# A change to a kernel

A Trainium2 kernel in raw Bass for eight cores. Each change is traced through the code before it is run; then its result is given, and at the end why.

## The inputs

From the reference program:

~~~python
kernel_name = 'mk_conv_preact_d2_conv_nhwc256_b5a441'
_drawn_inputs = setup_inputs
def setup_inputs(seed: int = 0):
    np.random.seed(seed)
    _w = jnp.asarray
    def _rec_inputs():
        import jax
        import jax.numpy as jnp
        _gk = jax.random.key(seed)
        x = -8.268e-05 + 0.9999 * jax.random.normal(jax.random.fold_in(_gk, 1), (16, 112, 112, 256), jnp.float32)
        return x
    x = _rec_inputs()
    def _L0_conv_setup():
        import jax, jax.numpy as jnp
        import numpy as np
        @jax.custom_vjp
        def ste_sign(x):
            return jnp.where(x >= 0, jnp.ones((), x.dtype), -jnp.ones((), x.dtype))
        def _ste_fwd(x):
            return (ste_sign(x), x)
        def _ste_bwd(x, g):
            return (g * (jnp.abs(x) <= 1).astype(g.dtype),)
        ste_sign.defvjp(_ste_fwd, _ste_bwd)
        key = jax.random.key(seed)
        k1, k2 = jax.random.split(key)
        x = jax.random.normal(k1, (16, 112, 112, 256), dtype=jnp.float32)
        kernel = jax.random.normal(k2, (3, 3, 256, 1), dtype=jnp.float32) * 0.1
        return {'x': x, 'kernel': kernel}
    _L0_conv_all = _L0_conv_setup()
    _L0_conv_in = {k: v for k, v in _L0_conv_all.items() if k in ('kernel', )}
    del _L0_conv_all
    def _L1_conv_setup():
        import jax, jax.numpy as jnp
        import numpy as np
        @jax.custom_vjp
        def ste_sign(x):
            return jnp.where(x >= 0, jnp.ones((), x.dtype), -jnp.ones((), x.dtype))
        def _ste_fwd(x):
            return (ste_sign(x), x)
        def _ste_bwd(x, g):
            return (g * (jnp.abs(x) <= 1).astype(g.dtype),)
        ste_sign.defvjp(_ste_fwd, _ste_bwd)
        key = jax.random.key(seed)
        k1, k2 = jax.random.split(key)
        x = jax.random.normal(k1, (16, 112, 112, 256), dtype=jnp.float32)
        kernel = jax.random.normal(k2, (3, 3, 256, 1), dtype=jnp.float32) * 0.1
        return {'x': x, 'kernel': kernel}
    _L1_conv_all = _L1_conv_setup()
    _L1_conv_in = {k: v for k, v in _L1_conv_all.items() if k in ('kernel', )}
    del _L1_conv_all
    return {
        "x": x,
        "L0_conv_kernel": _L0_conv_in["kernel"],
        "L1_conv_kernel": _L1_conv_in["kernel"],
    }
def setup_inputs(seed=0):
    import zlib
    import numpy as np
    out = dict(_drawn_inputs(seed))
    spreads = {}
    factors = {}
    for name, (base, spread) in spreads.items():
        noise = np.random.default_rng([zlib.crc32(name.encode()), seed]).standard_normal(out[name].shape)
        drawn = base * np.exp(spread * noise) if base else spread * noise
        out[name] = jnp.asarray(drawn.astype(out[name].dtype))
    for name, factor in factors.items():
        out[name] = (out[name] * factor).astype(out[name].dtype)
    return out
~~~

## The kernel

This version passes the check below.

~~~python
from contextlib import ExitStack
import numpy as np
import concourse.bass as bass
from concourse import mybir
from concourse.bass_utils import run_bass_kernel_spmd
ALU = mybir.AluOpType
ACT = mybir.ActivationFunctionType
F32 = mybir.dt.float32
BF16 = mybir.dt.bfloat16
FP8 = mybir.dt.float8e4
U32 = mybir.dt.uint32
BYTE = mybir.dt.uint8
NCORES = 8
N, H, W, C = 16, 112, 112, 256
GROUP = 8
CC = C // NCORES
GROUPS = CC // GROUP
ITEMS = GROUPS * N
BLOCK = 4
BLOCKS = ITEMS // BLOCK
LAYERS = 2
TAPS = 3
M = 128
PITCH = H + 1
BAND_ROW = TAPS * PITCH
CHANNEL_BANDS = LAYERS * BAND_ROW
GAP = M - PITCH + 1
FIRST_BANDS = GROUP * CHANNEL_BANDS
OTHERS_AT = FIRST_BANDS + GAP
BANDS = CC * CHANNEL_BANDS + GAP
BAND_W = BANDS + GAP
ROW_W = M + BANDS + M
BAND_ROWS = CC * LAYERS
FIRST_ROWS = GROUP * LAYERS
COPIES = 28
BUFFERS = 7
SLOTS = 4
SLOT_PITCH = 128
MEAN1_AT = W
MEANS0_AT = W + 1
PAIR = 2
AHEAD = 3
HALF = GROUP // 2
SINGLE_BLOCKS = 3
SINGLE = SINGLE_BLOCKS * BLOCK
LEAD = 6
BEFORE_ROWS = 2
BEFORE_BANDS = 4
BEFORE_OTHERS = 8
GAIN_FROM = 3
BY_SCALAR = (1, 3)
COMPARE_LEAD = 3
WARM_UP = (40, 14, 4)
RING = 2
SUMS = 16
PAIRS = SUMS // PAIR
STORE_ITEMS = 2
HALVED = 2
CONSTANTS = 2 + 2 * LAYERS
DMA = 16
def sign_conv_kernel(nc, x, k, out):
    band_rows = nc.dram_tensor("band_rows", [COPIES, ROW_W], BYTE, kind="Internal").ap()
    with ExitStack() as ctx:
        def sb(name, shape, dt):
            return ctx.enter_context(nc.sbuf_tensor(name, shape, dt))
        def sem(name):
            return ctx.enter_context(nc.semaphore(name))
        blocks = sb("blocks", [H, BUFFERS, BLOCK, GROUP, W], F32)
        bands = sb("bands", [H + 1, BAND_W], FP8)
        signs = [sb(f"signs{layer}", [H + layer, RING, GROUP, W + 2], BF16) for layer in range(LAYERS)]
        unread = [sb(f"unread{layer}", [H, RING, GROUP, W], BF16) for layer in range(LAYERS)]
        pair_sums = sb("pair_sums", [H, PAIRS, 1 + PAIR], F32)
        other_totals = sb("other_totals", [H, SUMS], F32)
        means0 = sb("means0", [H, 2, PAIR], F32)
        conv_sums = sb("conv_sums", [H, SUMS], F32)
        compared = sb("compared", [H, GROUP, W], BF16)
        averager = sb("averager", [H, H], F32)
        idle = sb("idle", [H, M], BF16)
        taps = sb("taps", [BAND_ROWS, TAPS, TAPS], F32)
        tap_rows = sb("tap_rows", [BAND_ROWS, BAND_ROW + 1], FP8)
        zeros = sb("zeros", [COPIES, M], FP8)
        tap_sums = sb("tap_sums", [BAND_ROWS, 3, TAPS], F32)
        sum_rows = sb("sum_rows", [BAND_ROWS, BAND_ROW + 1], FP8)
        slots = ctx.enter_context(nc.psum_tensor("slots", [M, SLOTS, GROUP, SLOT_PITCH], F32))
        taps_loaded = sem("taps_loaded")
        idle_set = sem("idle_set")
        zeros_set = sem("zeros_set")
        taps_signed = sem("taps_signed")
        taps_placed = sem("taps_placed")
        tap_sums_ready = sem("tap_sums_ready")
        sum_rows_ready = sem("sum_rows_ready")
        first_rows_stored = sem("first_rows_stored")
        other_rows_stored = sem("other_rows_stored")
        first_bands = sem("first_bands")
        other_bands = sem("other_bands")
        sums_row = sem("sums_row")
        constants_set = sem("constants_set")
        first_loaded = [sem(f"first_loaded{i}") for i in range(SINGLE)]
        loaded = [sem(f"loaded{b}") for b in range(BUFFERS)]
        stored = [sem(f"stored{b}") for b in range(BUFFERS)]
        image_sum_ready = sem("image_sum_ready")
        conv_sum_ready = sem("conv_sum_ready")
        own_mean0_ready = sem("own_mean0_ready")
        means_ready = sem("means_ready")
        means0_taken = sem("means0_taken")
        sign_ready = [sem("sign0_ready"), sem("sign1_ready")]
        conv_ready = [sem("conv0_ready"), sem("conv1_ready")]
        added = sem("added")
        totals_ready = sem("totals_ready")
        compared_ready = sem("compared_ready")
        def item(i):
            b, j = divmod(i, BLOCK)
            return blocks[:, b % BUFFERS, j, :, :]
        def slot(i):
            return slots[0:H, i % SLOTS, :, 0:W]
        def carried(i):
            return (i + AHEAD) // PAIR if (i + AHEAD) % PAIR == 0 and i + AHEAD < ITEMS else None
        def taken(i):
            return i // PAIR - SLOTS // PAIR + 1
        def mean1_of(i):
            return slots[0:H, i % SLOTS, 0, MEAN1_AT:MEAN1_AT + 1]
        def carried_means0(i):
            return slots[0:H, i % SLOTS, 0, MEANS0_AT:MEANS0_AT + PAIR]
        def mean1_and_carried(i):
            return slots[0:H, i % SLOTS, 0, MEAN1_AT:MEANS0_AT + PAIR]
        def own_mean0(i):
            return slots[0:H, i % SLOTS, 0, MEANS0_AT:MEANS0_AT + 1]
        def mean0_of(i):
            return means0[:, i // PAIR % 2, i % PAIR:i % PAIR + 1]
        def by_scalar(i):
            return SINGLE <= i < ITEMS and i % BLOCK in BY_SCALAR
        def image_sum(i):
            return pair_sums[:, i // PAIR % PAIRS, 1 + i % PAIR:2 + i % PAIR]
        def conv_sum(i):
            return conv_sums[:, i % SUMS:i % SUMS + 1]
        def total_of(i):
            if carried(i) is not None:
                return pair_sums[:, carried(i) % PAIRS, 0:1]
            return other_totals[:, i % SUMS:i % SUMS + 1]
        def total_and_carried(i):
            return pair_sums[:, carried(i) % PAIRS, :]
        def sign_of(layer, i):
            return signs[layer][0:H, i % RING, :, 1:W + 1]
        def valid(i):
            return 0 <= i < ITEMS
        def store_items(b):
            return STORE_ITEMS if b + 1 < BLOCKS else 1
        def parts(i):
            return [slice(0, GROUP)] if i < ITEMS - HALVED else [slice(0, HALF), slice(HALF, GROUP)]
        def parts_before(i):
            return i + max(0, i - (ITEMS - HALVED))
        def store_rows(queue, first, end, at, signal):
            queue.dma_start(
                band_rows[:, M + at:M + at + (end - first) * BAND_ROW].rearrange("r (c t) -> c r t", c=end - first),
                tap_rows[first:end, 0:BAND_ROW].bitcast(BYTE).unsqueeze(1).broadcast_to([end - first, COPIES, BAND_ROW])
            ).then_inc(signal, DMA)
        def store_zeros(queue, at, count, signal):
            queue.dma_start(band_rows[:, at:at + count], zeros[:, 0:count].bitcast(BYTE)).then_inc(signal, DMA)
        def load_bands(queue, first, end, signal):
            for h in range(0, H, COPIES):
                src = bass.AP(band_rows.tensor, M + 1 - h + first, [[ROW_W - 1, COPIES], [1, end - first]])
                queue.dma_start(bands[h:h + COPIES, first:end].bitcast(BYTE), src).then_inc(signal, DMA)
        block = ctx.enter_context(nc.Block())
        @block.sync
        def _(sp):
            def load(b):
                if b >= BUFFERS:
                    sp.wait_ge(stored[b % BUFFERS], b // BUFFERS * (BLOCK // STORE_ITEMS) * DMA)
                sp.dma_start(blocks[:, b % BUFFERS, :, :, :], x[b]).then_inc(loaded[b % BUFFERS], DMA)
            def load_first(i):
                sp.dma_start(item(i), x[i // BLOCK, :, i % BLOCK, :, :]).then_inc(first_loaded[i], DMA)
            def store(i, items, channels):
                b, j = divmod(i, BLOCK)
                sp.dma_start(out[b, :, j:j + items, channels, :], blocks[:, b % BUFFERS, j:j + items, channels, :]
                             ).then_inc(stored[b % BUFFERS], DMA)
            def load_sums(first, end, at):
                end_at = at + (end - first) * BAND_ROW
                sp.dma_start(bands[H:H + 1, at:end_at].bitcast(BYTE).rearrange("p (c t) -> p c t", c=end - first),
                             sum_rows[first:end, 0:BAND_ROW].bitcast(BYTE)).then_inc(sums_row, DMA)
                sp.dma_start(bands[H:H + 1, end_at:end_at + GAP].bitcast(BYTE), zeros[0:1, 0:GAP].bitcast(BYTE)
                             ).then_inc(sums_row, DMA)
            for i in range(BEFORE_ROWS):
                load_first(i)
            sp.wait_ge(first_rows_stored, 3 * DMA)
            for i in range(BEFORE_ROWS, BEFORE_BANDS):
                load_first(i)
            sp.wait_ge(sum_rows_ready, 3)
            load_sums(0, FIRST_ROWS, 0)
            load_sums(FIRST_ROWS, BAND_ROWS, OTHERS_AT)
            sp.wait_ge(first_bands, H // COPIES * DMA)
            for i in range(BEFORE_BANDS, BEFORE_OTHERS):
                load_first(i)
            store_zeros(sp, ROW_W - M, M, other_rows_stored)
            store_rows(sp, FIRST_ROWS, BAND_ROWS, OTHERS_AT, other_rows_stored)
            for i in range(BEFORE_OTHERS, SINGLE):
                load_first(i)
            sp.wait_ge(other_rows_stored, 2 * DMA)
            load_bands(sp, OTHERS_AT, BAND_W, other_bands)
            for b in range(SINGLE_BLOCKS, BUFFERS):
                load(b)
            for b in range(BLOCKS):
                count = store_items(b)
                for i in range(b * BLOCK, (b + 1) * BLOCK, count):
                    for part, channels in enumerate(parts(i)):
                        sp.wait_ge(added, parts_before(i) + count + part)
                        store(i, count, channels)
                if b >= 1 and b - 1 + BUFFERS < BLOCKS:
                    load(b - 1 + BUFFERS)
            for b in range(BUFFERS):
                sp.wait_ge(stored[b], sum(len(parts(i)) for c in range(b, BLOCKS, BUFFERS)
                                          for i in range(c * BLOCK, (c + 1) * BLOCK, store_items(c))) * DMA)
        @block.gpsimd
        def _(pool):
            nc.gpsimd.memset(signs[1][96:H + 1, :, :, :], 1.0).then_inc(constants_set, 1)
            fills = [(signs[layer][0:H, :, :, edge:edge + 1], beside)
                     for layer, beside in enumerate((0.0, 0.5)) for edge in (0, W + 1)]
            fills += [(averager[:, :], 1.0 / (H * W * GROUP))]
            for count, (where, value) in enumerate(fills):
                pool.wait_ge(constants_set, count + 1)
                nc.gpsimd.memset(where, value).then_inc(constants_set, 1)
            for i in range(ITEMS):
                pool.wait_ge(conv_sum_ready, i + 1)
                if i >= SUMS:
                    pool.wait_ge(means_ready, i - SUMS + 1)
                nc.gpsimd.tensor_tensor(total_of(i), image_sum(i), conv_sum(i), ALU.subtract).then_inc(totals_ready, 1)
        @block.scalar
        def _(act):
            def sum_image(i):
                b, j = divmod(i, BLOCK)
                if i < SINGLE:
                    act.wait_ge(first_loaded[i], DMA)
                elif j == 0:
                    whole = sum(c % BUFFERS == b % BUFFERS for c in range(SINGLE_BLOCKS, b + 1))
                    act.wait_ge(loaded[b % BUFFERS], whole * DMA)
                if i >= SUMS:
                    act.wait_ge(means_ready, i - SUMS + 1)
                if i >= RING:
                    act.wait_ge(image_sum_ready, i - RING + 1)
                nc.scalar.activation(unread[0][:, i % RING, :, :], item(i), ACT.Copy,
                                     accum_out=image_sum(i)).then_inc(image_sum_ready, 1)
            def sum_conv(i):
                act.wait_ge(conv_ready[0], i + 1)
                if i >= SUMS:
                    act.wait_ge(means_ready, i - SUMS + 1)
                if i >= RING:
                    act.wait_ge(conv_sum_ready, i - RING + 1)
                nc.scalar.activation(unread[1][:, i % RING, :, :], slot(i), ACT.Copy,
                                     accum_out=conv_sum(i)).then_inc(conv_sum_ready, 1)
            def take_means(i):
                act.wait_ge(means_ready, i + 1)
                nc.scalar.copy(means0[:, carried(i) % 2, :], carried_means0(i)).then_inc(means0_taken, 1)
            def compare(i):
                act.wait_ge(means0_taken, taken(i))
                if any(map(by_scalar, range(i))):
                    act.wait_ge(sign_ready[0], max(filter(by_scalar, range(i))) + 1)
                nc.scalar.activation(compared[:, :, :], item(i), ACT.Sign, bias=mean0_of(i), scale=-1.0
                                     ).then_inc(compared_ready, 1)
            act.dma_start(taps[:, :, :], k.rearrange("c l a b -> (c l) a b")).then_inc(taps_loaded, DMA)
            act.wait_ge(zeros_set, 2)
            store_zeros(act, 0, M, first_rows_stored)
            store_zeros(act, M + FIRST_BANDS, GAP, first_rows_stored)
            act.wait_ge(taps_placed, TAPS)
            store_rows(act, 0, FIRST_ROWS, 0, first_rows_stored)
            sum_image(0)
            act.wait_ge(first_rows_stored, 3 * DMA)
            load_bands(act, 0, OTHERS_AT - 1, first_bands)
            summed = SLOTS
            for i in range(1, summed):
                sum_image(i)
            for i in range(ITEMS):
                if i >= 1 and carried(i - 1) is not None:
                    take_means(i - 1)
                sum_conv(i)
                end = min(summed + (1 if i < GAIN_FROM else 2), i + 1 + LEAD, ITEMS)
                for j in range(summed, end):
                    sum_image(j)
                summed = end
                if by_scalar(i + COMPARE_LEAD):
                    compare(i + COMPARE_LEAD)
        @block.vector
        def _(dve):
            nc.vector.memset(idle[:, :].bitcast(U32), 0).then_inc(idle_set, 1)
            nc.vector.memset(tap_rows[:, :].bitcast(U32), 0).then_inc(zeros_set, 1)
            nc.vector.memset(zeros[:, :].bitcast(U32), 0).then_inc(zeros_set, 1)
            dve.wait_ge(taps_loaded, DMA)
            nc.vector.tensor_scalar(taps[:, :, :], taps[:, :, :], 0.0, 0.5,
                                    ALU.is_ge, ALU.subtract).then_inc(taps_signed, 1)
            dve.wait_ge(taps_signed, 1)
            dve.wait_ge(zeros_set, 2)
            row = tap_rows[:, 0:BAND_ROW].rearrange("c (d t) -> c d t", d=TAPS)
            for dy in range(TAPS):
                nc.vector.tensor_scalar(row[:, :, TAPS - 1 - dy], taps[:, dy, :],
                                        -4.0, None, ALU.mult, saturate=False).then_inc(taps_placed, 1)
            upper, lower, whole = (tap_sums[:, s, :] for s in range(3))
            nc.vector.tensor_tensor(upper, taps[:, 0, :], taps[:, 1, :], ALU.add).then_inc(tap_sums_ready, 1)
            nc.vector.tensor_tensor(lower, taps[:, 1, :], taps[:, 2, :], ALU.add).then_inc(tap_sums_ready, 1)
            dve.wait_ge(tap_sums_ready, 2)
            nc.vector.tensor_tensor(whole, upper, taps[:, 2, :], ALU.add).then_inc(tap_sums_ready, 1)
            dve.wait_ge(tap_sums_ready, 3)
            sums = sum_rows[:, 0:BAND_ROW].rearrange("c (d t) -> c d t", d=TAPS)
            nc.vector.tensor_scalar(sums, whole.unsqueeze(2).broadcast_to([BAND_ROWS, TAPS, PITCH]),
                                    2.0, None, ALU.mult, saturate=False).then_inc(sum_rows_ready, 1)
            dve.wait_ge(sum_rows_ready, 1)
            nc.vector.tensor_scalar(sums[:, :, 0], lower, 2.0, None, ALU.mult,
                                    saturate=False).then_inc(sum_rows_ready, 1)
            nc.vector.tensor_scalar(sums[:, :, H - 1], upper, 2.0, None, ALU.mult,
                                    saturate=False).then_inc(sum_rows_ready, 1)
            dve.wait_ge(constants_set, CONSTANTS)
            def sign0(i):
                if i < SLOTS:
                    dve.wait_ge(own_mean0_ready, i + 1)
                else:
                    dve.wait_ge(means0_taken, taken(i))
                if i >= RING:
                    dve.wait_ge(conv_ready[0], i - RING + 1)
                if by_scalar(i):
                    dve.wait_ge(compared_ready, sum(map(by_scalar, range(i + 1))))
                    nc.vector.tensor_scalar(sign_of(0, i), compared[:, :, :], 0.0, 0.5,
                                            ALU.is_le, ALU.subtract).then_inc(sign_ready[0], 1)
                else:
                    mean = own_mean0(i) if i < SLOTS else mean0_of(i)
                    nc.vector.tensor_scalar(sign_of(0, i), item(i), mean, 0.5,
                                            ALU.is_ge, ALU.subtract).then_inc(sign_ready[0], 1)
            def bit1(i):
                dve.wait_ge(means_ready, i + 1)
                if i >= RING:
                    dve.wait_ge(conv_ready[1], i - RING + 1)
                nc.vector.scalar_tensor_tensor(sign_of(1, i), slot(i), mean1_of(i), item(i),
                                               ALU.add, ALU.is_le).then_inc(sign_ready[1], 1)
            def add(i):
                for part, channels in enumerate(parts(i)):
                    dve.wait_ge(conv_ready[1], parts_before(i) + 1 + part)
                    nc.vector.tensor_tensor(item(i)[:, channels, :], item(i)[:, channels, :], slot(i)[:, channels, :],
                                            ALU.subtract).then_inc(added, 1)
            for t in range(-1, ITEMS + 3):
                if valid(t + 1):
                    sign0(t + 1)
                if valid(t - 2):
                    bit1(t - 2)
                if valid(t - 3):
                    add(t - 3)
        @block.tensor
        def _(pe):
            def warm_up(count):
                for _ in range(count):
                    nc.tensor.matmul(slots[:, SLOTS - 1, 0, :], idle[:, :], idle[:, :], start=True, stop=True,
                                     skip_group_check=True)
            def bring_own_mean0(i):
                pe.wait_ge(image_sum_ready, i + 1)
                nc.tensor.matmul(own_mean0(i), averager[:, :], image_sum(i),
                                 start=True, stop=True, skip_group_check=True).then_inc(own_mean0_ready, 1)
            def means(i):
                pe.wait_ge(totals_ready, i + 1)
                if carried(i) is None:
                    where, what = mean1_of(i), total_of(i)
                else:
                    pe.wait_ge(image_sum_ready, (carried(i) + 1) * PAIR)
                    where, what = mean1_and_carried(i), total_and_carried(i)
                nc.tensor.matmul(where, averager[:, :], what,
                                 start=False, stop=True, skip_group_check=True).then_inc(means_ready, 1)
            def take_slot(i):
                if i >= SLOTS:
                    pe.wait_ge(added, i - SLOTS + 1)
            def conv(layer, i):
                g = i // N
                if i == 0:
                    pe.wait_ge(first_bands, H // COPIES * DMA)
                    if layer == 1:
                        pe.wait_ge(sums_row, 4 * DMA)
                elif i == N:
                    pe.wait_ge(other_bands, H // COPIES * DMA)
                pe.wait_ge(sign_ready[layer], i + 1)
                for c in range(GROUP):
                    for dx in range(TAPS):
                        at = (((g * GROUP + c) * LAYERS + layer) * TAPS + dx) * PITCH + (GAP if g else 0)
                        last = nc.tensor.matmul(
                            slots[:, i % SLOTS, c, 0:W], bands[0:H + layer, at:at + M],
                            signs[layer][:, i % RING, c, dx:dx + W],
                            start=(layer == 0 and c % HALF == 0 and dx == 0), stop=(layer == 1 and dx == TAPS - 1),
                            skip_group_check=True)
                    if layer == 1 and any(c + 1 == channels.stop for channels in parts(i)):
                        last.then_inc(conv_ready[1], 1)
                if layer == 0:
                    last.then_inc(conv_ready[0], 1)
            pe.wait_ge(idle_set, 1)
            warm_up(WARM_UP[0])
            pe.wait_ge(constants_set, CONSTANTS)
            for i in range(len(WARM_UP) - 1):
                bring_own_mean0(i)
                warm_up(WARM_UP[i + 1])
            for t in range(ITEMS + 3):
                if valid(t - 3):
                    conv(1, t - 3)
                if valid(t):
                    take_slot(t)
                    conv(0, t)
                if t + 2 < SLOTS:
                    bring_own_mean0(t + 2)
                if valid(t - 1):
                    means(t - 1)
def build_program():
    nc = bass.Bass("TRN2", target_bir_lowering=False)
    x = nc.dram_tensor("x", [BLOCKS, H, BLOCK, GROUP, W], F32, kind="ExternalInput").ap()
    k = nc.dram_tensor("k", [CC, LAYERS, TAPS, TAPS], F32, kind="ExternalInput").ap()
    out = nc.dram_tensor("out", [BLOCKS, H, BLOCK, GROUP, W], F32, kind="ExternalOutput").ap()
    sign_conv_kernel(nc, x, k, out)
    return nc
def kernel(x, L0_conv_kernel, L1_conv_kernel):
    x = np.asarray(x).reshape(N // BLOCK, BLOCK, H, W, NCORES, GROUPS, GROUP).transpose(4, 5, 0, 2, 1, 6, 3)
    x = np.ascontiguousarray(x).reshape(NCORES, BLOCKS, H, BLOCK, GROUP, W)
    k = np.stack([np.asarray(a).reshape(TAPS, TAPS, C).transpose(2, 0, 1)
                  for a in (L0_conv_kernel, L1_conv_kernel)], axis=1)
    in_maps = [{"x": x[c], "k": np.ascontiguousarray(k[c * CC:(c + 1) * CC])} for c in range(NCORES)]
    res = run_bass_kernel_spmd(build_program(), in_maps, core_ids=list(range(NCORES)))
    out = np.stack([res.results[c]["out"] for c in range(NCORES)])
    out = out.reshape(NCORES, GROUPS, N // BLOCK, H, BLOCK, GROUP, W).transpose(2, 4, 3, 6, 0, 1, 5)
    return np.ascontiguousarray(out).reshape(N, H, W, C)
~~~

## The check

Each version is built for the chip and then run in the instruction-level simulator with its race detector on. The run must end, and the outputs must be finite and agree with the reference within bounds. A version can fail by a data race, a semaphore race, a deadlock, NaN or inf, wrong values, a read of memory that it has not written, or a refusal by the build. The simulator fills memory that was never written with NaN and refuses most reads of bytes that still belong to an earlier tile. The race detector takes semaphore waits and drains, with what follows from them, as order. Queue order serves between TensorE's matmuls and transposes, except in the row-tile case below; on another engine it does not order a compute instruction's write after an earlier compute instruction's read, whatever the distance. It also counts as data races, when nothing orders them, two engines on one PSUM bank and 32-partition quadrant, reads included; two matmuls from different row tiles of one tiling mode into one bank and quadrant; and two Pool instructions in which different Q7 cores both read or both write the same 16 partitions, the cores being counted from each operand's start partition. A wait on an engine's compute instruction covers its earlier compute instructions. Most reads of SBUF or PSUM bytes last written under another tensor's name are refused, padding included.

## Change 1, to the kernel above

~~~diff
--- before.py
+++ after.py
@@ -34,29 +34,27 @@
 FIRST_ROWS = GROUP * LAYERS
 COPIES = 28
 BUFFERS = 7
-SLOTS = 4
-SLOT_PITCH = 128
-MEAN1_AT = W
-MEANS0_AT = W + 1
 PAIR = 2
-AHEAD = 3
-HALF = GROUP // 2
+PAIRS = ITEMS // PAIR
+BLOCK_PAIRS = BLOCK // PAIR
+SLOTS = 2
+SLOT_PITCH = 256
+MEAN1_AT = PAIR * W
+MEANS0_AT = MEAN1_AT + PAIR
+HALVES = 2
+HALF = GROUP // HALVES
+BANK_CHANNELS = 512 // SLOT_PITCH
 SINGLE_BLOCKS = 3
 SINGLE = SINGLE_BLOCKS * BLOCK
-LEAD = 6
+LEAD = 4
 BEFORE_ROWS = 2
 BEFORE_BANDS = 4
 BEFORE_OTHERS = 8
-GAIN_FROM = 3
-BY_SCALAR = (1, 3)
-COMPARE_LEAD = 3
 WARM_UP = (40, 14, 4)
 RING = 2
-SUMS = 16
-PAIRS = SUMS // PAIR
-STORE_ITEMS = 2
-HALVED = 2
-CONSTANTS = 2 + 2 * LAYERS
+SUMS = 8
+HALVED = 1
+CONSTANTS = 7
 DMA = 16
 def sign_conv_kernel(nc, x, k, out):
     band_rows = nc.dram_tensor("band_rows", [COPIES, ROW_W], BYTE, kind="Internal").ap()
@@ -67,12 +65,11 @@
             return ctx.enter_context(nc.semaphore(name))
         blocks = sb("blocks", [H, BUFFERS, BLOCK, GROUP, W], F32)
         bands = sb("bands", [H + 1, BAND_W], FP8)
-        signs = [sb(f"signs{layer}", [H + layer, RING, GROUP, W + 2], BF16) for layer in range(LAYERS)]
+        signs = [sb(f"signs{layer}", [H + 1, RING, GROUP, PAIR, W + 2], BF16) for layer in range(LAYERS)]
         unread = [sb(f"unread{layer}", [H, RING, GROUP, W], BF16) for layer in range(LAYERS)]
-        pair_sums = sb("pair_sums", [H, PAIRS, 1 + PAIR], F32)
-        other_totals = sb("other_totals", [H, SUMS], F32)
-        means0 = sb("means0", [H, 2, PAIR], F32)
-        conv_sums = sb("conv_sums", [H, SUMS], F32)
+        pair_sums = sb("pair_sums", [H, SUMS, 2 * PAIR], F32)
+        means = sb("means", [H, SLOTS, 2 * PAIR], F32)
+        conv_sums = sb("conv_sums", [H, SUMS, PAIR], F32)
         compared = sb("compared", [H, GROUP, W], BF16)
         averager = sb("averager", [H, H], F32)
         idle = sb("idle", [H, M], BF16)
@@ -93,7 +90,8 @@
         other_rows_stored = sem("other_rows_stored")
         first_bands = sem("first_bands")
         other_bands = sem("other_bands")
-        sums_row = sem("sums_row")
+        first_sums = sem("first_sums")
+        other_sums = sem("other_sums")
         constants_set = sem("constants_set")
         first_loaded = [sem(f"first_loaded{i}") for i in range(SINGLE)]
         loaded = [sem(f"loaded{b}") for b in range(BUFFERS)]
@@ -101,54 +99,47 @@
         image_sum_ready = sem("image_sum_ready")
         conv_sum_ready = sem("conv_sum_ready")
         own_mean0_ready = sem("own_mean0_ready")
+        totals_ready = sem("totals_ready")
         means_ready = sem("means_ready")
-        means0_taken = sem("means0_taken")
-        sign_ready = [sem("sign0_ready"), sem("sign1_ready")]
-        conv_ready = [sem("conv0_ready"), sem("conv1_ready")]
+        means_taken = sem("means_taken")
+        compared_ready = sem("compared_ready")
+        sign0_ready = sem("sign0_ready")
+        conv0_ready = sem("conv0_ready")
+        sign1_ready = sem("sign1_ready")
+        conv1_ready = sem("conv1_ready")
         added = sem("added")
-        totals_ready = sem("totals_ready")
-        compared_ready = sem("compared_ready")
+        def pair(p):
+            b, q = divmod(p, BLOCK_PAIRS)
+            return blocks[:, b % BUFFERS, q * PAIR:(q + 1) * PAIR, :, :]
         def item(i):
-            b, j = divmod(i, BLOCK)
-            return blocks[:, b % BUFFERS, j, :, :]
-        def slot(i):
-            return slots[0:H, i % SLOTS, :, 0:W]
-        def carried(i):
-            return (i + AHEAD) // PAIR if (i + AHEAD) % PAIR == 0 and i + AHEAD < ITEMS else None
-        def taken(i):
-            return i // PAIR - SLOTS // PAIR + 1
+            return pair(i // PAIR)[:, i % PAIR, :, :]
+        def channels_of(half):
+            return slice(half * HALF, (half + 1) * HALF)
+        def slot_of(i):
+            j = i % PAIR
+            return slots[0:H, i // PAIR % SLOTS, :, j * W:(j + 1) * W]
+        def means1_and_carried(p):
+            return slots[0:H, p % SLOTS, 0, MEAN1_AT:MEANS0_AT + PAIR]
+        def means1(p):
+            return slots[0:H, p % SLOTS, 0, MEAN1_AT:MEANS0_AT]
         def mean1_of(i):
-            return slots[0:H, i % SLOTS, 0, MEAN1_AT:MEAN1_AT + 1]
-        def carried_means0(i):
-            return slots[0:H, i % SLOTS, 0, MEANS0_AT:MEANS0_AT + PAIR]
-        def mean1_and_carried(i):
-            return slots[0:H, i % SLOTS, 0, MEAN1_AT:MEANS0_AT + PAIR]
-        def own_mean0(i):
-            return slots[0:H, i % SLOTS, 0, MEANS0_AT:MEANS0_AT + 1]
+            return means[:, i // PAIR % SLOTS, i % PAIR:i % PAIR + 1]
         def mean0_of(i):
-            return means0[:, i // PAIR % 2, i % PAIR:i % PAIR + 1]
+            if i < SLOTS * PAIR:
+                return slots[0:H, i // PAIR, i % PAIR * BANK_CHANNELS, MEANS0_AT:MEANS0_AT + 1]
+            return means[:, i // PAIR % SLOTS, PAIR + i % PAIR:PAIR + i % PAIR + 1]
+        def image_sums(p):
+            return pair_sums[:, (p - SLOTS) % SUMS, PAIR:2 * PAIR]
+        def image_sum(i):
+            return image_sums(i // PAIR)[:, i % PAIR:i % PAIR + 1]
         def by_scalar(i):
-            return SINGLE <= i < ITEMS and i % BLOCK in BY_SCALAR
-        def image_sum(i):
-            return pair_sums[:, i // PAIR % PAIRS, 1 + i % PAIR:2 + i % PAIR]
-        def conv_sum(i):
-            return conv_sums[:, i % SUMS:i % SUMS + 1]
-        def total_of(i):
-            if carried(i) is not None:
-                return pair_sums[:, carried(i) % PAIRS, 0:1]
-            return other_totals[:, i % SUMS:i % SUMS + 1]
-        def total_and_carried(i):
-            return pair_sums[:, carried(i) % PAIRS, :]
-        def sign_of(layer, i):
-            return signs[layer][0:H, i % RING, :, 1:W + 1]
-        def valid(i):
-            return 0 <= i < ITEMS
-        def store_items(b):
-            return STORE_ITEMS if b + 1 < BLOCKS else 1
-        def parts(i):
-            return [slice(0, GROUP)] if i < ITEMS - HALVED else [slice(0, HALF), slice(HALF, GROUP)]
-        def parts_before(i):
-            return i + max(0, i - (ITEMS - HALVED))
+            return SLOTS * PAIR <= i < ITEMS and i % PAIR == 1
+        def scalar_signs(i):
+            return sum(map(by_scalar, range(i)))
+        def sign_of(layer, i, channels):
+            return signs[layer][0:H, i // PAIR % RING, channels, i % PAIR, 1:W + 1]
+        def halved(p):
+            return p >= PAIRS - HALVED
         def store_rows(queue, first, end, at, signal):
             queue.dma_start(
                 band_rows[:, M + at:M + at + (end - first) * BAND_ROW].rearrange("r (c t) -> c r t", c=end - first),
@@ -160,36 +151,35 @@
             for h in range(0, H, COPIES):
                 src = bass.AP(band_rows.tensor, M + 1 - h + first, [[ROW_W - 1, COPIES], [1, end - first]])
                 queue.dma_start(bands[h:h + COPIES, first:end].bitcast(BYTE), src).then_inc(signal, DMA)
+        def load_sums(queue, first, end, at, signal):
+            end_at = at + (end - first) * BAND_ROW
+            queue.dma_start(bands[H:H + 1, at:end_at].bitcast(BYTE).rearrange("p (c t) -> p c t", c=end - first),
+                            sum_rows[first:end, 0:BAND_ROW].bitcast(BYTE)).then_inc(signal, DMA)
+            queue.dma_start(bands[H:H + 1, end_at:end_at + GAP].bitcast(BYTE), zeros[0:1, 0:GAP].bitcast(BYTE)
+                            ).then_inc(signal, DMA)
         block = ctx.enter_context(nc.Block())
         @block.sync
         def _(sp):
             def load(b):
                 if b >= BUFFERS:
-                    sp.wait_ge(stored[b % BUFFERS], b // BUFFERS * (BLOCK // STORE_ITEMS) * DMA)
+                    sp.wait_ge(stored[b % BUFFERS], b // BUFFERS * BLOCK_PAIRS * DMA)
                 sp.dma_start(blocks[:, b % BUFFERS, :, :, :], x[b]).then_inc(loaded[b % BUFFERS], DMA)
             def load_first(i):
                 sp.dma_start(item(i), x[i // BLOCK, :, i % BLOCK, :, :]).then_inc(first_loaded[i], DMA)
-            def store(i, items, channels):
-                b, j = divmod(i, BLOCK)
-                sp.dma_start(out[b, :, j:j + items, channels, :], blocks[:, b % BUFFERS, j:j + items, channels, :]
+            def store(p, channels):
+                b, q = divmod(p, BLOCK_PAIRS)
+                sp.dma_start(out[b, :, q * PAIR:(q + 1) * PAIR, channels, :], pair(p)[:, :, channels, :]
                              ).then_inc(stored[b % BUFFERS], DMA)
-            def load_sums(first, end, at):
-                end_at = at + (end - first) * BAND_ROW
-                sp.dma_start(bands[H:H + 1, at:end_at].bitcast(BYTE).rearrange("p (c t) -> p c t", c=end - first),
-                             sum_rows[first:end, 0:BAND_ROW].bitcast(BYTE)).then_inc(sums_row, DMA)
-                sp.dma_start(bands[H:H + 1, end_at:end_at + GAP].bitcast(BYTE), zeros[0:1, 0:GAP].bitcast(BYTE)
-                             ).then_inc(sums_row, DMA)
             for i in range(BEFORE_ROWS):
                 load_first(i)
             sp.wait_ge(first_rows_stored, 3 * DMA)
             for i in range(BEFORE_ROWS, BEFORE_BANDS):
                 load_first(i)
-            sp.wait_ge(sum_rows_ready, 3)
-            load_sums(0, FIRST_ROWS, 0)
-            load_sums(FIRST_ROWS, BAND_ROWS, OTHERS_AT)
             sp.wait_ge(first_bands, H // COPIES * DMA)
             for i in range(BEFORE_BANDS, BEFORE_OTHERS):
                 load_first(i)
+            sp.wait_ge(sum_rows_ready, 3)
+            load_sums(sp, FIRST_ROWS, BAND_ROWS, OTHERS_AT, other_sums)
             store_zeros(sp, ROW_W - M, M, other_rows_stored)
             store_rows(sp, FIRST_ROWS, BAND_ROWS, OTHERS_AT, other_rows_stored)
             for i in range(BEFORE_OTHERS, SINGLE):
@@ -198,31 +188,35 @@
             load_bands(sp, OTHERS_AT, BAND_W, other_bands)
             for b in range(SINGLE_BLOCKS, BUFFERS):
                 load(b)
-            for b in range(BLOCKS):
-                count = store_items(b)
-                for i in range(b * BLOCK, (b + 1) * BLOCK, count):
-                    for part, channels in enumerate(parts(i)):
-                        sp.wait_ge(added, parts_before(i) + count + part)
-                        store(i, count, channels)
-                if b >= 1 and b - 1 + BUFFERS < BLOCKS:
+            for p in range(PAIRS):
+                if halved(p):
+                    for half in range(HALVES):
+                        sp.wait_ge(added, HALVES * p + half + 1)
+                        store(p, channels_of(half))
+                else:
+                    sp.wait_ge(added, HALVES * (p + 1))
+                    store(p, slice(0, GROUP))
+                b, q = divmod(p, BLOCK_PAIRS)
+                if q == BLOCK_PAIRS - 1 and b >= 1 and b - 1 + BUFFERS < BLOCKS:
                     load(b - 1 + BUFFERS)
             for b in range(BUFFERS):
-                sp.wait_ge(stored[b], sum(len(parts(i)) for c in range(b, BLOCKS, BUFFERS)
-                                          for i in range(c * BLOCK, (c + 1) * BLOCK, store_items(c))) * DMA)
+                sp.wait_ge(stored[b], sum(HALVES if halved(p) else 1 for p in range(PAIRS)
+                                          if p // BLOCK_PAIRS % BUFFERS == b) * DMA)
         @block.gpsimd
         def _(pool):
-            nc.gpsimd.memset(signs[1][96:H + 1, :, :, :], 1.0).then_inc(constants_set, 1)
-            fills = [(signs[layer][0:H, :, :, edge:edge + 1], beside)
-                     for layer, beside in enumerate((0.0, 0.5)) for edge in (0, W + 1)]
-            fills += [(averager[:, :], 1.0 / (H * W * GROUP))]
-            for count, (where, value) in enumerate(fills):
-                pool.wait_ge(constants_set, count + 1)
-                nc.gpsimd.memset(where, value).then_inc(constants_set, 1)
-            for i in range(ITEMS):
-                pool.wait_ge(conv_sum_ready, i + 1)
-                if i >= SUMS:
-                    pool.wait_ge(means_ready, i - SUMS + 1)
-                nc.gpsimd.tensor_tensor(total_of(i), image_sum(i), conv_sum(i), ALU.subtract).then_inc(totals_ready, 1)
+            nc.gpsimd.memset(signs[0][96:H + 1, :, :, :, :], -1.0).then_inc(constants_set, 1)
+            nc.gpsimd.memset(signs[1][96:H + 1, :, :, :, :], 1.0).then_inc(constants_set, 1)
+            pool.wait_ge(constants_set, 2)
+            for layer, beside in enumerate((-0.5, 0.5)):
+                for edge in (0, W + 1):
+                    nc.gpsimd.memset(signs[layer][0:H, :, :, :, edge:edge + 1], beside).then_inc(constants_set, 1)
+            nc.gpsimd.memset(averager[:, :], 1.0 / (H * W * GROUP)).then_inc(constants_set, 1)
+            for p in range(PAIRS):
+                pool.wait_ge(conv_sum_ready, PAIR * (p + 1))
+                if p >= SUMS:
+                    pool.wait_ge(means_ready, p - SUMS + 1)
+                nc.gpsimd.tensor_tensor(pair_sums[:, p % SUMS, 0:PAIR], image_sums(p), conv_sums[:, p % SUMS, :],
+                                        ALU.subtract).then_inc(totals_ready, 1)
         @block.scalar
         def _(act):
             def sum_image(i):
@@ -232,27 +226,25 @@
                 elif j == 0:
                     whole = sum(c % BUFFERS == b % BUFFERS for c in range(SINGLE_BLOCKS, b + 1))
                     act.wait_ge(loaded[b % BUFFERS], whole * DMA)
-                if i >= SUMS:
-                    act.wait_ge(means_ready, i - SUMS + 1)
+                if i // PAIR >= SUMS:
+                    act.wait_ge(totals_ready, i // PAIR - SUMS + 1)
                 if i >= RING:
                     act.wait_ge(image_sum_ready, i - RING + 1)
                 nc.scalar.activation(unread[0][:, i % RING, :, :], item(i), ACT.Copy,
                                      accum_out=image_sum(i)).then_inc(image_sum_ready, 1)
             def sum_conv(i):
-                act.wait_ge(conv_ready[0], i + 1)
-                if i >= SUMS:
-                    act.wait_ge(means_ready, i - SUMS + 1)
+                p = i // PAIR
+                act.wait_ge(conv0_ready, p + 1)
+                if p >= SUMS:
+                    act.wait_ge(totals_ready, p - SUMS + 1)
                 if i >= RING:
                     act.wait_ge(conv_sum_ready, i - RING + 1)
-                nc.scalar.activation(unread[1][:, i % RING, :, :], slot(i), ACT.Copy,
-                                     accum_out=conv_sum(i)).then_inc(conv_sum_ready, 1)
-            def take_means(i):
-                act.wait_ge(means_ready, i + 1)
-                nc.scalar.copy(means0[:, carried(i) % 2, :], carried_means0(i)).then_inc(means0_taken, 1)
+                nc.scalar.activation(unread[1][:, i % RING, :, :], slot_of(i), ACT.Copy,
+                                     accum_out=conv_sums[:, p % SUMS, i % PAIR:i % PAIR + 1]).then_inc(conv_sum_ready, 1)
             def compare(i):
-                act.wait_ge(means0_taken, taken(i))
-                if any(map(by_scalar, range(i))):
-                    act.wait_ge(sign_ready[0], max(filter(by_scalar, range(i))) + 1)
+                act.wait_ge(means_taken, i // PAIR - SLOTS + 1)
+                if scalar_signs(i):
+                    act.wait_ge(sign0_ready, max(filter(by_scalar, range(i))) + 1)
                 nc.scalar.activation(compared[:, :, :], item(i), ACT.Sign, bias=mean0_of(i), scale=-1.0
                                      ).then_inc(compared_ready, 1)
             act.dma_start(taps[:, :, :], k.rearrange("c l a b -> (c l) a b")).then_inc(taps_loaded, DMA)
@@ -264,19 +256,22 @@
             sum_image(0)
             act.wait_ge(first_rows_stored, 3 * DMA)
             load_bands(act, 0, OTHERS_AT - 1, first_bands)
-            summed = SLOTS
+            act.wait_ge(sum_rows_ready, 3)
+            load_sums(act, 0, FIRST_ROWS, 0, first_sums)
+            summed = SLOTS * PAIR
             for i in range(1, summed):
                 sum_image(i)
-            for i in range(ITEMS):
-                if i >= 1 and carried(i - 1) is not None:
-                    take_means(i - 1)
-                sum_conv(i)
-                end = min(summed + (1 if i < GAIN_FROM else 2), i + 1 + LEAD, ITEMS)
-                for j in range(summed, end):
-                    sum_image(j)
+            for p in range(PAIRS):
+                for j in range(PAIR):
+                    sum_conv(p * PAIR + j)
+                end = min(summed + 2 * PAIR, (p + 1 + LEAD) * PAIR, ITEMS)
+                for i in range(summed, end):
+                    sum_image(i)
                 summed = end
-                if by_scalar(i + COMPARE_LEAD):
-                    compare(i + COMPARE_LEAD)
+                if p + SLOTS < PAIRS:
+                    for i in range((p + SLOTS) * PAIR, (p + SLOTS + 1) * PAIR):
+                        if by_scalar(i):
+                            compare(i)
         @block.vector
         def _(dve):
             nc.vector.memset(idle[:, :].bitcast(U32), 0).then_inc(idle_set, 1)
@@ -307,97 +302,115 @@
                                     saturate=False).then_inc(sum_rows_ready, 1)
             dve.wait_ge(constants_set, CONSTANTS)
             def sign0(i):
-                if i < SLOTS:
-                    dve.wait_ge(own_mean0_ready, i + 1)
+                p = i // PAIR
+                if p >= RING:
+                    dve.wait_ge(conv0_ready, p - RING + 1)
+                if by_scalar(i):
+                    dve.wait_ge(compared_ready, scalar_signs(i + 1))
+                    nc.vector.tensor_scalar(sign_of(0, i, slice(0, GROUP)), compared[:, :, :], 0.0, 1.0,
+                                            ALU.is_le, ALU.subtract).then_inc(sign0_ready, 1)
                 else:
-                    dve.wait_ge(means0_taken, taken(i))
-                if i >= RING:
-                    dve.wait_ge(conv_ready[0], i - RING + 1)
-                if by_scalar(i):
-                    dve.wait_ge(compared_ready, sum(map(by_scalar, range(i + 1))))
-                    nc.vector.tensor_scalar(sign_of(0, i), compared[:, :, :], 0.0, 0.5,
-                                            ALU.is_le, ALU.subtract).then_inc(sign_ready[0], 1)
-                else:
-                    mean = own_mean0(i) if i < SLOTS else mean0_of(i)
-                    nc.vector.tensor_scalar(sign_of(0, i), item(i), mean, 0.5,
-                                            ALU.is_ge, ALU.subtract).then_inc(sign_ready[0], 1)
-            def bit1(i):
-                dve.wait_ge(means_ready, i + 1)
-                if i >= RING:
-                    dve.wait_ge(conv_ready[1], i - RING + 1)
-                nc.vector.scalar_tensor_tensor(sign_of(1, i), slot(i), mean1_of(i), item(i),
-                                               ALU.add, ALU.is_le).then_inc(sign_ready[1], 1)
-            def add(i):
-                for part, channels in enumerate(parts(i)):
-                    dve.wait_ge(conv_ready[1], parts_before(i) + 1 + part)
-                    nc.vector.tensor_tensor(item(i)[:, channels, :], item(i)[:, channels, :], slot(i)[:, channels, :],
-                                            ALU.subtract).then_inc(added, 1)
-            for t in range(-1, ITEMS + 3):
-                if valid(t + 1):
-                    sign0(t + 1)
-                if valid(t - 2):
-                    bit1(t - 2)
-                if valid(t - 3):
-                    add(t - 3)
+                    if p < SLOTS:
+                        dve.wait_ge(own_mean0_ready, i + 1)
+                    else:
+                        dve.wait_ge(means_taken, p - SLOTS + 1)
+                    nc.vector.tensor_scalar(sign_of(0, i, slice(0, GROUP)), item(i), mean0_of(i), 1.0,
+                                            ALU.is_ge, ALU.subtract).then_inc(sign0_ready, 1)
+            def take_means(p):
+                dve.wait_ge(means_ready, p + 1)
+                taken, brought = means[:, p % SLOTS, :], means1_and_carried(p)
+                if p + SLOTS >= PAIRS:
+                    taken, brought = means[:, p % SLOTS, 0:PAIR], means1(p)
+                nc.vector.tensor_copy(taken, brought).then_inc(means_taken, 1)
+            def bit1(p, half):
+                if p >= RING:
+                    dve.wait_ge(conv1_ready, HALVES * (p - RING + 1))
+                channels = channels_of(half)
+                for i in range(p * PAIR, (p + 1) * PAIR):
+                    nc.vector.scalar_tensor_tensor(sign_of(1, i, channels), slot_of(i)[:, channels, :], mean1_of(i),
+                                                   item(i)[:, channels, :], ALU.add, ALU.is_le).then_inc(sign1_ready, 1)
+            def add(p, half):
+                dve.wait_ge(conv1_ready, HALVES * p + half + 1)
+                channels = channels_of(half)
+                where = pair(p)[:, :, channels, :]
+                taken = slots[0:H, p % SLOTS, channels, 0:PAIR * W].rearrange("h c (j w) -> h j c w", j=PAIR)
+                nc.vector.tensor_tensor(where, where, taken, ALU.subtract).then_inc(added, 1)
+            for i in range(SLOTS * PAIR):
+                sign0(i)
+            for p in range(PAIRS):
+                take_means(p)
+                dve.wait_ge(means_taken, p + 1)
+                for half in range(HALVES):
+                    bit1(p, half)
+                if p + SLOTS < PAIRS:
+                    for i in range((p + SLOTS) * PAIR, (p + SLOTS + 1) * PAIR):
+                        sign0(i)
+                for half in range(HALVES):
+                    add(p, half)
         @block.tensor
         def _(pe):
             def warm_up(count):
                 for _ in range(count):
-                    nc.tensor.matmul(slots[:, SLOTS - 1, 0, :], idle[:, :], idle[:, :], start=True, stop=True,
+                    nc.tensor.matmul(slots[:, SLOTS - 1, GROUP - 1, 0:M], idle[:, :], idle[:, :], start=True, stop=True,
                                      skip_group_check=True)
             def bring_own_mean0(i):
                 pe.wait_ge(image_sum_ready, i + 1)
-                nc.tensor.matmul(own_mean0(i), averager[:, :], image_sum(i),
+                nc.tensor.matmul(mean0_of(i), averager[:, :], image_sum(i),
                                  start=True, stop=True, skip_group_check=True).then_inc(own_mean0_ready, 1)
-            def means(i):
-                pe.wait_ge(totals_ready, i + 1)
-                if carried(i) is None:
-                    where, what = mean1_of(i), total_of(i)
+            def means(p):
+                pe.wait_ge(totals_ready, p + 1)
+                if p + SLOTS < PAIRS:
+                    pe.wait_ge(image_sum_ready, (p + SLOTS + 1) * PAIR)
+                    where, what = means1_and_carried(p), pair_sums[:, p % SUMS, :]
                 else:
-                    pe.wait_ge(image_sum_ready, (carried(i) + 1) * PAIR)
-                    where, what = mean1_and_carried(i), total_and_carried(i)
+                    where, what = means1(p), pair_sums[:, p % SUMS, 0:PAIR]
                 nc.tensor.matmul(where, averager[:, :], what,
                                  start=False, stop=True, skip_group_check=True).then_inc(means_ready, 1)
-            def take_slot(i):
-                if i >= SLOTS:
-                    pe.wait_ge(added, i - SLOTS + 1)
-            def conv(layer, i):
-                g = i // N
-                if i == 0:
-                    pe.wait_ge(first_bands, H // COPIES * DMA)
+            def conv(layer, p):
+                g = p * PAIR // N
+                if layer == 0:
+                    if p == 0:
+                        pe.wait_ge(first_bands, H // COPIES * DMA)
+                        pe.wait_ge(first_sums, 2 * DMA)
+                    elif p * PAIR == N:
+                        pe.wait_ge(other_bands, H // COPIES * DMA)
+                        pe.wait_ge(other_sums, 2 * DMA)
+                    pe.wait_ge(sign0_ready, (p + 1) * PAIR)
+                for half in range(HALVES):
                     if layer == 1:
-                        pe.wait_ge(sums_row, 4 * DMA)
-                elif i == N:
-                    pe.wait_ge(other_bands, H // COPIES * DMA)
-                pe.wait_ge(sign_ready[layer], i + 1)
-                for c in range(GROUP):
-                    for dx in range(TAPS):
-                        at = (((g * GROUP + c) * LAYERS + layer) * TAPS + dx) * PITCH + (GAP if g else 0)
-                        last = nc.tensor.matmul(
-                            slots[:, i % SLOTS, c, 0:W], bands[0:H + layer, at:at + M],
-                            signs[layer][:, i % RING, c, dx:dx + W],
-                            start=(layer == 0 and c % HALF == 0 and dx == 0), stop=(layer == 1 and dx == TAPS - 1),
-                            skip_group_check=True)
-                    if layer == 1 and any(c + 1 == channels.stop for channels in parts(i)):
-                        last.then_inc(conv_ready[1], 1)
+                        pe.wait_ge(sign1_ready, (HALVES * p + half + 1) * PAIR)
+                    elif p >= SLOTS:
+                        pe.wait_ge(added, HALVES * (p - SLOTS) + half + 1)
+                    for c in range(half * HALF, (half + 1) * HALF):
+                        for dx in range(TAPS):
+                            at = (((g * GROUP + c) * LAYERS + layer) * TAPS + dx) * PITCH + (GAP if g else 0)
+                            last = nc.tensor.matmul(
+                                slots[:, p % SLOTS, c, 0:PAIR * W], bands[:, at:at + M],
+                                signs[layer][:, p % RING, c, :, dx:dx + W],
+                                start=(layer == 0 and c % BANK_CHANNELS == 0 and dx == 0),
+                                stop=(layer == 1 and dx == TAPS - 1), skip_group_check=True)
+                    if layer == 1:
+                        last.then_inc(conv1_ready, 1)
                 if layer == 0:
-                    last.then_inc(conv_ready[0], 1)
+                    last.then_inc(conv0_ready, 1)
             pe.wait_ge(idle_set, 1)
             warm_up(WARM_UP[0])
             pe.wait_ge(constants_set, CONSTANTS)
-            for i in range(len(WARM_UP) - 1):
-                bring_own_mean0(i)
-                warm_up(WARM_UP[i + 1])
-            for t in range(ITEMS + 3):
-                if valid(t - 3):
-                    conv(1, t - 3)
-                if valid(t):
-                    take_slot(t)
-                    conv(0, t)
-                if t + 2 < SLOTS:
-                    bring_own_mean0(t + 2)
-                if valid(t - 1):
-                    means(t - 1)
+            bring_own_mean0(0)
+            warm_up(WARM_UP[1])
+            bring_own_mean0(1)
+            warm_up(WARM_UP[2])
+            conv(0, 0)
+            bring_own_mean0(2)
+            bring_own_mean0(3)
+            conv(0, 1)
+            means(0)
+            for p in range(PAIRS):
+                conv(1, p)
+                if p + 1 < PAIRS:
+                    means(p + 1)
+                if p + SLOTS < PAIRS:
+                    conv(0, p + SLOTS)
 def build_program():
     nc = bass.Bass("TRN2", target_bir_lowering=False)
     x = nc.dram_tensor("x", [BLOCKS, H, BLOCK, GROUP, W], F32, kind="ExternalInput").ap()
~~~

### Trace

1. The hunks, in order:
- Constants: SLOTS 2, SLOT_PITCH 256, PAIRS 32, MEAN1_AT 224, MEANS0_AT 226, BANK_CHANNELS 2, LEAD 4, SUMS 8, HALVED 1, CONSTANTS 7.
- Buffers: `signs` gain a PAIR dimension and row 112 on both layers; `pair_sums` [H,8,4], `means` [H,2,4], `conv_sums` [H,8,2].
- Semaphores: `first_sums`/`other_sums` replace `sums_row`; `means_taken` replaces `means0_taken`.
- Helpers: pair, slot and mean indices.
- SP: stores per pair, and the second half of the sums row.
- Pool: fills and totals per pair.
- ACT: `load_sums` for the first rows, sums, and compares of odd items.
- DVE: take_means, bit1 and add by halves.
- PE: one matmul covers two items (224 columns).

2. Space and banks. `signs` take 2·8·2·114·2 = 7296 B each, 7296 B more in total, beside blocks 100352 and bands 21728; the sum stays near 147 KiB. `slots` is 2·8·256·4 = 16384 B, all 8 banks. Channel pair c, c+1 fills one bank; slot 0 has banks 0-3, slot 1 banks 4-7. A 224-column output stays in one bank, and columns 224-227 hold means. The add's PSUM operand is [112,2,4,112], three free dims, which fits the three 3-D patterns the Trainium skill gives for tensor-tensor. The moving operand is [113,2,112].

3. Does layer 0's new arithmetic hold? `ALU.is_ge, ALU.subtract` with 1.0 gives bit−1 = (s−1)/2. The band is −2k, so the product is −ks + k. Row 112 is −1.0 times the tap sum k, which removes the k, including the first and last rows through `lower` and `upper`. Side columns of −0.5 stand for s = 0. Layer 1 has bit, 0.5 and +1.0. Both give −conv. The values are exact small integers.

4. Row 112 of bands: the first load covers 0..5424 plus 16 zeros to 5440; the largest group-0 read ends at 47·113+128 = 5439. The other covers 5440..21728; the largest read ends at 21599+128 = 21727. conv(0,0) waits `first_sums` 32, and p=8 (16 = N) waits `other_sums` 32. ACT waits `sum_rows_ready` 3 before reading sum_rows. On SP the same wait also precedes `store_rows` of tap_rows, written earlier on DVE. Closed.

5. Pool fills: two memsets from partition 96, distinct tensors and equal core counting. Fills from partition 0 would put other cores on partitions 96-111, and `pool.wait_ge(constants_set, 2)` separates them. The four edges and averager all start at 0 and are disjoint. 2+4+1 = 7 matches CONSTANTS. Row 112 is not touched by the edge fills.

6. Start-up in PSUM. Own means go to column 226 of banks 0, 1, 4, 5. Does PE write bank 1 while DVE reads bank 0 for sign0(0)? Different banks. conv(0,0) waits `sign0_ready` 2, so both reads are finished before banks 0-3 are written; sign0(2), (3) read banks 4, 5, and conv(0,1) waits 4. Warm-up writes bank 7 only. By the Trainium skill's PSUM page a start matmul clears the bits of its whole bank. conv(0,p) starts on each even c, so odd c overwrites first and then accumulates, and the means matmul with start=False finds columns 224-227 clear, even after own means.

7. pair_sums rows. Image sums of pair p lie in row (p−2)%8, columns 2:4; totals in row p%8, columns 0:2. means(0) reads row 0: totals 0 and images 2. It waits image_sum_ready 6; ACT has 8 after iteration 0. means(1) needs 8, also there. At p=30 and 31 only columns 0:2 are read. Overwrite by pair 8: row 6 held pair 0; ACT waits `totals_ready` 1. Pair 10 overwrites row 0, pair 2: totals_ready 3 comes through conv(0,2), which PE issues after means(0), so the carried read is covered too. Pool's write at p=8 waits means_ready 1, and conv_sums reuse waits totals_ready. Closed.

8. The `means` ring on DVE, where queue order does not protect a write after a read. take_means(2) overwrites row 0, read by bit1(0), by sign0(4), and by ACT compare(5). It waits means_ready 3, which follows totals 3, conv_sum 6, conv0_ready 3, sign0_ready 6. sign0(5) is issued after bit1(0) and waited on compared_ready. All reads are covered. The new write is followed by `dve.wait_ge(means_taken, p + 1)` before bit1 uses it as a scalar.

9. `compared` has one copy. compare(5) has no predecessor; compare(7) waits sign0_ready 6, sign0(5) being the sixth. compared_ready for item 7 is scalar_signs(8) = 2. Polarity: sign(mean−x) ≤ 0 is x ≥ mean. The item itself was loaded before ACT's own sum of it.

10. Slot sharing by halves. At p, conv(1,p) half 0 waits sign1_ready 4p+2 and writes the first two banks while bit1(p,1) reads the last two. add(p,0) waits conv1_ready 2p+1 and reads the first two while PE writes the last two. conv(0,p+2) half 0 waits added 2p+1 while add(p,1) reads the last two. ACT's sum_conv(p) finishes before means(p) through totals; take_means(p) follows means_ready. sum_conv(p+1) uses the other slot. Does means(p+1) meet a DVE access of its bank 0? DVE is still in slot p until take_means(p+1), which waits for it. No shared bank remains.

11. In-place add: its write of channels follows bit1's read of the same half by conv1_ready ← sign1_ready; earlier sign0, sum_image and compare reads are covered by sign0_ready. sign0 into `signs[0]` waits conv0_ready p−1; bit1 waits conv1_ready 2(p−1).

12. Deadlock, middle trip p=10. ACT sum_conv(20), (21) needs conv(0,10), PE iteration 8. Its images reach pair 14. compare(25) waits means_taken 11: means(10) follows conv(1,9), needing bit1(9) only; DVE's take_means(10) follows sign0(22), (23), whose compare(23) is in ACT iteration 9, and add(9). No cycle. Last: PE p=29 issues conv(0,31), p=30 means(31), p=31 conv(1,31).

13. Stores: each block gives two increments of 16; load(7) waits stored[0] 32. The last pair stores in halves at added 63 and 64, and buffer 15%7 = 1 sums blocks 1, 8, 15: 2+2+3 = 7 stores. The inner `def means` in the PE block shadows the tensor only there; mean0_of uses the outer one.

14. Memsets now carry four free dims, [2,8,2,1]. The Trainium skill speaks of a 4-D tensor layout for an operand, and these dims have one common stride. This is a slight remaining doubt, not a fault.

15. Forecast: no fault was found. The riskiest new access is DVE's overwrite of `means` against ACT's and its own reads, closed by `dve.wait_ge(means_ready, p + 1)` with its chain back to sign0_ready. The version should pass.

Verdict before the run: it passes the check (chance of passing: 88 in 100).

### Result

The version passed the check. It also gave the right result on a Trainium2 chip.

## Why change 1 passed

A near version failed with a data race:

~~~text
PsumBankConflict: PSUM bank conflict (core 0): DVE READ(slots) and the earlier Activation READ(slots) both use PSUM bank 0, partitions 0-31, and nothing orders them: the earlier instruction is Activation instruction #21 and engine DVE is only synchronized with Activation instructions through #18.
Prior Instruction I-306 : ACT TensorCopy out=[dt.float32@means0_set:[[4, 112], [1, 2]]] in=[dt.float32@slots_set+226:[[4096, 112], [1, 2]]]  update:S[means0_taken]++1
[cut]
~~~

From that version to this one (the hunks that bear on the fault; 2 others are left out):

~~~diff
--- before.py
+++ after.py
@@ -124,12 +124,9 @@
             return slots[0:H, p % SLOTS, 0, MEAN1_AT:MEANS0_AT]
         def mean1_of(i):
-            at = MEAN1_AT + i % PAIR
-            return slots[0:H, i // PAIR % SLOTS, 0, at:at + 1]
-        def carried_means0(p):
-            return slots[0:H, p % SLOTS, 0, MEANS0_AT:MEANS0_AT + PAIR]
+            return means[:, i // PAIR % SLOTS, i % PAIR:i % PAIR + 1]
         def mean0_of(i):
             if i < SLOTS * PAIR:
                 return slots[0:H, i // PAIR, i % PAIR * BANK_CHANNELS, MEANS0_AT:MEANS0_AT + 1]
-            return means0[:, i // PAIR % SLOTS, i % PAIR:i % PAIR + 1]
+            return means[:, i // PAIR % SLOTS, PAIR + i % PAIR:PAIR + i % PAIR + 1]
         def image_sums(p):
             return pair_sums[:, (p - SLOTS) % SUMS, PAIR:2 * PAIR]
@@ -245,9 +242,6 @@
                 nc.scalar.activation(unread[1][:, i % RING, :, :], slot_of(i), ACT.Copy,
                                      accum_out=conv_sums[:, p % SUMS, i % PAIR:i % PAIR + 1]).then_inc(conv_sum_ready, 1)
-            def take_means0(p):
-                act.wait_ge(means_ready, p + 1)
-                nc.scalar.copy(means0[:, p % SLOTS, :], carried_means0(p)).then_inc(means0_taken, 1)
             def compare(i):
-                act.wait_ge(means0_taken, i // PAIR - SLOTS + 1)
+                act.wait_ge(means_taken, i // PAIR - SLOTS + 1)
                 if scalar_signs(i):
                     act.wait_ge(sign0_ready, max(filter(by_scalar, range(i))) + 1)
@@ -276,5 +270,4 @@
                 summed = end
                 if p + SLOTS < PAIRS:
-                    take_means0(p)
                     for i in range((p + SLOTS) * PAIR, (p + SLOTS + 1) * PAIR):
                         if by_scalar(i):
@@ -321,9 +314,14 @@
                         dve.wait_ge(own_mean0_ready, i + 1)
                     else:
-                        dve.wait_ge(means0_taken, p - SLOTS + 1)
+                        dve.wait_ge(means_taken, p - SLOTS + 1)
                     nc.vector.tensor_scalar(sign_of(0, i, slice(0, GROUP)), item(i), mean0_of(i), 1.0,
                                             ALU.is_ge, ALU.subtract).then_inc(sign0_ready, 1)
+            def take_means(p):
+                dve.wait_ge(means_ready, p + 1)
+                taken, brought = means[:, p % SLOTS, :], means1_and_carried(p)
+                if p + SLOTS >= PAIRS:
+                    taken, brought = means[:, p % SLOTS, 0:PAIR], means1(p)
+                nc.vector.tensor_copy(taken, brought).then_inc(means_taken, 1)
             def bit1(p, half):
-                dve.wait_ge(means_ready, p + 1)
                 if p >= RING:
                     dve.wait_ge(conv1_ready, HALVES * (p - RING + 1))
@@ -341,4 +339,6 @@
                 sign0(i)
             for p in range(PAIRS):
+                take_means(p)
+                dve.wait_ge(means_taken, p + 1)
                 for half in range(HALVES):
                     bit1(p, half)
~~~

The weakest place was bank 0 of each slot's four: it holds channels 0 and 1 and also the mean columns 224 to 227. The deciding rule comes from the checker's description and the message: two engines reading one PSUM bank and quadrant need an order. The Trainium skill's PSUM page agrees for the chip.

In the near version ACT's `take_means0` copied columns 226 and 227 after `means_ready`. DVE's `bit1` waited for the same count and then read the same bank. The message names that ACT copy (`slots_set+226`, signalling `means0_taken`). The unordered DVE read is likely the one in `bit1`.

Here DVE makes the copy. Its `dve.wait_ge(means_ready, p + 1)` also orders it after ACT's last read of the slot, since `means(p)` waits on `totals_ready`, and those totals wait on `conv_sum_ready`. `bit1` takes its scalar from SBUF after `dve.wait_ge(means_taken, p + 1)`. ACT's next read of that slot waits for `conv0_ready`, whose matmuls wait for `added`.

The kernel before the change kept an ACT copy safely: `sign0(t + 1)` waited on `means0_taken` before `bit1(t - 2)` was issued.

The trace in hindsight. Step 10 decided it: "ACT's sum_conv(p) finishes before means(p) through totals; take_means(p) follows means_ready". Step 8 closes the new copy's overwrite of `means`.

False in step 1: "row 112 on both layers" as a gain. Layer 1 already had it through `H + layer`; only layer 0 gains it. False in step 2: "near 147 KiB". The tensors sum to 147440 B, about 144 KiB. Neither touches the verdict.

Step 14's doubt over four free dims is settled for the build and, by the right chip result, for the chip.

To carry over. When a kernel packs small means into a PSUM bank beside data, check every pair of engines that reads that bank after the same wait. Moving the small copy onto the engine that reads the data removes the pair, provided the other engine's earlier reads are ordered too.
